# Moving the second-last batch's FFN down projection, second residual and its statistics earlier, the projection's first half into the end of the last round

A Trainium2 kernel in raw Bass, reviewed for correctness before it was run.

## The reference

~~~python
import numpy as np
import jax
import jax.numpy as jnp
def _softmax(x, axis=-1):
    return jax.nn.softmax(x, axis=axis)
def _gelu(x):
    return jax.nn.gelu(x, approximate=True)
def _silu(x):
    return jax.nn.silu(x)
def _sigmoid(x):
    return jax.nn.sigmoid(x)
def _layernorm(x, axis=-1, eps=1e-05):
    m = jnp.mean(x, axis=axis, keepdims=True)
    v = jnp.var(x, axis=axis, keepdims=True)
    return (x - m) / jnp.sqrt(v + eps)
def _scatter_add(tgt, idx, src, axis=0):
    return tgt.at[idx].add(src)
def _segment_sum(src, seg, n):
    return jax.ops.segment_sum(src, seg, n)
kernel_name = 'mk_seq_postln_d1_jaxref_r8_d8bcbc'
def setup_inputs(seed: int=0):
    np.random.seed(seed)
    _w = jnp.asarray
    def _L0_attn_setup():
        import jax, jax.numpy as jnp
        import numpy as np
        NUM_HEADS = 16
        key = jax.random.key(seed)
        ks = jax.random.split(key, 5)
        B, S, D = (2, 256, 128)
        q = jax.random.normal(ks[0], (B, S, D), dtype=jnp.float32)
        k = jax.random.normal(ks[1], (B, S, D), dtype=jnp.float32)
        v = jax.random.normal(ks[2], (B, S, D), dtype=jnp.float32)
        in_w = jax.random.normal(ks[3], (3 * D, D), dtype=jnp.float32) * 0.02
        qkv_bias = jnp.zeros((3 * D,), dtype=jnp.float32)
        out_w = jax.random.normal(ks[4], (D, D), dtype=jnp.float32) * 0.02
        out_b = jnp.zeros((D,), dtype=jnp.float32)
        return {'q': q, 'k': k, 'v': v, 'in_w': in_w, 'qkv_bias': qkv_bias, 'out_w': out_w, 'out_b': out_b}
    _L0_attn_in = _L0_attn_setup()
    def _L0_ffn_setup():
        import jax, jax.numpy as jnp
        import numpy as np
        DIM = 128
        HIDDEN = 384
        SCALE = 1.0 / 127.0
        def _dequant(w_int, dtype):
            return w_int.astype(dtype) * jnp.asarray(SCALE, dtype)
        key = jax.random.key(seed)
        k_x, k_g, k_u, k_d = jax.random.split(key, 4)
        x = jax.random.normal(k_x, (4, 256, DIM), dtype=jnp.float32)
        w_gate = jax.random.randint(k_g, (HIDDEN, DIM), -127, 128, dtype=jnp.int32)
        w_up = jax.random.randint(k_u, (HIDDEN, DIM), -127, 128, dtype=jnp.int32)
        w_down = jax.random.randint(k_d, (DIM, HIDDEN), -127, 128, dtype=jnp.int32)
        return {'x': x, 'w_gate': w_gate, 'w_up': w_up, 'w_down': w_down}
    _L0_ffn_in = _L0_ffn_setup()
    _d = {'L0_attn_q': _L0_attn_in['q'], 'L0_attn_k': _L0_attn_in['k'], 'L0_attn_v': _L0_attn_in['v'], 'L0_attn_in_w': _L0_attn_in['in_w'], 'L0_attn_qkv_bias': _L0_attn_in['qkv_bias'], 'L0_attn_out_w': _L0_attn_in['out_w'], 'L0_attn_out_b': _L0_attn_in['out_b'], 'L0_ffn_w_gate': _L0_ffn_in['w_gate'], 'L0_ffn_w_up': _L0_ffn_in['w_up'], 'L0_ffn_w_down': _L0_ffn_in['w_down']}
    _x0 = _d['L0_attn_q']
    _d['L0_attn_q'] = jax.random.normal(jax.random.fold_in(jax.random.key(seed), 1), (8, 512, 128), dtype=_x0.dtype)
    del _x0
    return _d
def reference(L0_attn_q, L0_attn_k, L0_attn_v, L0_attn_in_w, L0_attn_qkv_bias, L0_attn_out_w, L0_attn_out_b, L0_ffn_w_gate, L0_ffn_w_up, L0_ffn_w_down):
    def _L0_attn_ref(q, k, v, in_w, qkv_bias, out_w, out_b):
        import jax, jax.numpy as jnp
        import numpy as np
        NUM_HEADS = 16
        B, S, D = q.shape
        H = NUM_HEADS
        hd = D // H
        scaling = float(hd) ** 0.5
        qkv = q @ in_w.T + qkv_bias
        qp, kp, vp = jnp.split(qkv, 3, axis=-1)
        def to_heads(t):
            return t.reshape(B, S, H, hd).transpose(0, 2, 1, 3)
        qh, kh, vh = (to_heads(qp), to_heads(kp), to_heads(vp))
        scores = jnp.einsum('bhsd,bhtd->bhst', qh, kh) / scaling
        weights = jax.nn.softmax(scores, axis=-1)
        out = jnp.einsum('bhst,bhtd->bhsd', weights, vh)
        out = out.transpose(0, 2, 1, 3).reshape(B, S, D)
        net = out @ out_w.T + out_b
        return net
    def _L0_ffn_ref(x, w_gate, w_up, w_down):
        import jax, jax.numpy as jnp
        import numpy as np
        DIM = 128
        HIDDEN = 384
        SCALE = 1.0 / 127.0
        def _dequant(w_int, dtype):
            return w_int.astype(dtype) * jnp.asarray(SCALE, dtype)
        wg = _dequant(w_gate, x.dtype)
        wu = _dequant(w_up, x.dtype)
        wd = _dequant(w_down, x.dtype)
        gate = jnp.einsum('bsd,hd->bsh', x, wg)
        up = jnp.einsum('bsd,hd->bsh', x, wu)
        h = jax.nn.silu(gate) * up
        return jnp.einsum('bsh,dh->bsd', h, wd)
    x = L0_attn_q
    x = _layernorm(x + _L0_attn_ref(x, L0_attn_k, L0_attn_v, L0_attn_in_w, L0_attn_qkv_bias, L0_attn_out_w, L0_attn_out_b), axis=-1)
    x = _layernorm(x + _L0_ffn_ref(x, L0_ffn_w_gate, L0_ffn_w_up, L0_ffn_w_down), axis=-1)
    return x
_drawn_inputs = setup_inputs
def setup_inputs(seed=0):
    import zlib
    import numpy as np
    out = dict(_drawn_inputs(seed))
    spreads = {'L0_attn_qkv_bias': (0.0, 0.1), 'L0_attn_out_b': (0.0, 0.1)}
    factors = {'L0_attn_in_w': 8.0}
    for name, (base, spread) in spreads.items():
        noise = np.random.default_rng([zlib.crc32(name.encode()), seed]).standard_normal(out[name].shape)
        drawn = base * np.exp(spread * noise) if base else spread * noise
        out[name] = jnp.asarray(drawn.astype(out[name].dtype))
    for name, factor in factors.items():
        out[name] = (out[name] * factor).astype(out[name].dtype)
    return out
~~~

## The kernel before

This version passed the check below.

Parts that the change does not touch are left out, as marked.

~~~python
from contextlib import ExitStack
import numpy as np
import concourse.bass as bass
from concourse import mybir
ALU = mybir.AluOpType
ACT = mybir.ActivationFunctionType
AX = mybir.AxisListType
F32 = mybir.dt.float32
BF16 = mybir.dt.bfloat16
I32 = mybir.dt.int32
P = 128
H = 16
HD = 8
G = 4
J = H // G
NT = 4
EPS = 1e-5
WEIGHT_SCALE = 1.0 / 127.0
PRODUCTS = 6
ROWS = HD * PRODUCTS
SHIFT_ROW = 96
SCORE_ROWS = 96
BANKS = 3
OROWS = 32
TWO_ONES = float(np.uint32(0x3F803F80).view(np.float32))
def transformer_layer(nc, x, in_w, qkv_bias, out_w, out_b, w_gate, w_up, w_down, out):
    B, S, D = x.shape
    HID = w_gate.shape[0]
    C = HID // P
    assert D == P and S == NT * P and HID == C * P and D == H * HD
    SCALING = float(HD) ** 0.5
    q_scratch = nc.dram_tensor("q_scratch", (B, P, PRODUCTS, S), BF16, kind="Internal").ap()
    k_scratch = nc.dram_tensor("k_scratch", (B, P, PRODUCTS, S), BF16, kind="Internal").ap()
    o_scratch = nc.dram_tensor("o_scratch", (B, H, OROWS, S), F32, kind="Internal").ap()
    r_scratch = nc.dram_tensor("r_scratch", (B, H, S), F32, kind="Internal").ap()
# ... lines 36 to 39 left out
    with ExitStack() as ctx:
        def sb(name, shape, dt=F32):
            return ctx.enter_context(nc.sbuf_tensor(name, shape, dt))
        def psum(name, shape):
            return ctx.enter_context(nc.psum_tensor(name, shape, F32))
        def sem(name):
            return ctx.enter_context(nc.semaphore(name))
# ... lines 47 to 175 left out
        LAST = B - 1
        EARLY = 2 * 16 - G * NT // 2
# ... lines 178 to 198 left out
        CATCH_UP_TURNS = (2, 6, 9, 13)
# ... lines 200 to 203 left out
        UP_BANKS = (2, 0, 1)
        def rows(half):
            return (2 * half, 2 * half + 1), slice(2 * half * P, 2 * (half + 1) * P)
        def rounds(eng, batch_round):
# ... lines 208 to 215 left out
        def _(sp):
# ... lines 217 to 331 left out
            for half in range(2):
                ts = slice(2 * half, 2 * half + 2)
                sp.wait_ge(result_made, LAST + half + 1)
                sp.dma_start(out_rows[LAST, :, ts, :], result[:, ts, :]).then_inc(result_stored, 16)
            sp.wait_ge(result_stored, 16 * (B + 1))
        @block.tensor
        def _(pe):
            pe.wait_ge(ident_made, 1)
            def keep_warm(count, bank):
                for _ in range(count):
                    pe.matmul(bank[:, 0:P], ident[:, :], ident[:, :], start=True, stop=True)
            def turn_ffn_weights():
                for w in range(3):
# ... lines 345 to 347 left out
                    for c in range(C):
                        last = pe.transpose(ps_b[:, w, c * P:(c + 1) * P], w_deq[:, w, c, :], ident[:, :])
                    last.then_inc(w_transposed, 1)
            def turn_x(n, bank=ps_m):
                pe.wait_ge(x_loaded, 16 * n + 16)
                for t in range(NT):
                    last = pe.transpose(bank[:, t * P:(t + 1) * P], x_in[:, t, :], ident[:, :])
                last.then_inc(xT_made, 1)
            def project_q(n, bank):
                pe.wait_ge(xT_kept, n + 1)
# ... lines 358 to 360 left out
            def project_v(bank):
                for t in range(NT):
                    last = pe.matmul(bank[:, t * P:(t + 1) * P], xT[:, t * P:(t + 1) * P], wT[:, 2, :],
                                     start=True, stop=True)
                last.then_inc(v_made, 1)
            def score_a(i, ahead, t, j, tile, before):
                g = ahead % G
                a = 16 * (G * i + ahead) + 4 * t + j
                free = a - since(tile, before) + 1
                if not isinstance(free, int) or free > 0:
                    pe.wait_ge(a_reduced, free)
                pe.matmul(ps_a[:, tile % BANKS, :], q_stack[0:SCORE_ROWS, g, j, t * P:(t + 1) * P],
                          k_stack[0:SCORE_ROWS, g, j, :], start=True, stop=True).then_inc(a_scored, 1)
            def wait_stack(i, ahead):
                pe.wait_ge(stack_filled[ahead % G], 32 * (i + ahead // G) + 32)
            def score_b(i, g, t, j):
                tile = 4 * (NT * g + t) + j
                free = 64 * i + tile - since(tile, 64) + 1
                if not isinstance(free, int) or free > 0:
                    pe.wait_ge(exp_done, free)
                pe.matmul(ps_b[:, tile % BANKS, :], k_stack[:, g, j, t * P:(t + 1) * P], q_stack[:, g, j, :],
                          start=True, stop=True).then_inc(b_scored, 1)
            def weigh_values(i, slot):
                g, t = slot // NT, slot % NT
                pe.wait_ge(exp_done, 4 * (16 * i + slot) + 4)
                if t == 0:
                    pe.wait_ge(v_filled, G * i + g + 1)
                    if not is_first(i):
                        if exists(i, g + 1):
                            split_of(i, g + 1)
                        else:
                            pe.wait_ge(o_kept, G * i + g)
                    elif g >= 1:
                        pe.wait_ge(o_kept, g)
                    else:
                        pe.wait_ge(q_kept, 6)
                for j in range(J):
                    last = pe.matmul(ps_o[OROWS * j:OROWS * j + OROWS, :], v_ones[:, g, t, j, :],
                                     probs[:, t % 2, j, :], start=(t == 0), stop=(t == NT - 1))
                last.then_inc(pv_done, 1)
            def turn_shift(i, ahead, bank):
                pe.wait_ge(a_reduced, 16 * (G * i + ahead) + 16)
                pe.transpose(bank[0:J * NT, 0:P], neg_max[:, ahead % 2, :], ident[:, :]).then_inc(shift_turned, 1)
            def project_out(ts, bank):
                for t in ts:
                    last = pe.matmul(bank[:, t * P:(t + 1) * P], oT_norm[:, t * P:(t + 1) * P], wT[:, 3, :],
                                     start=True, stop=True)
                last.then_inc(out_made, 1)
            def turn_x1(ts, bank):
                for t in ts:
                    last = pe.transpose(bank[:, t * P:(t + 1) * P], x1[:, t, :], ident[:, :])
                last.then_inc(x1T_made, 1)
            def gate(c, cols, bank):
                pe.matmul(bank[:, cols], gateT[:, c * P:(c + 1) * P], x1T[:, cols], start=True, stop=True
                          ).then_inc(gate_made, 1)
            def up(c, cols, bank):
                pe.matmul(bank[:, cols], upT[:, c * P:(c + 1) * P], x1T[:, cols], start=True, stop=True
                          ).then_inc(up_made, 1)
            def turn_outputs(g):
                pe.wait_ge(o_kept, G * LAST + g + 1)
                pe.wait_ge(a_reduced, 16 * G * B)
                if g >= 2:
                    pe.wait_ge(hidden_done, C * (LAST - 1) + UP_BANKS.index(g % BANKS) + 1)
                for t in range(NT):
                    last = pe.transpose(ps_a[:, g % BANKS, t * P:(t + 1) * P], o_raw[:, g % 2, t * P:(t + 1) * P],
                                        ident[:, :])
                last.then_inc(o_turned, 1)
            def down(half, bank):
                for t in (2 * half, 2 * half + 1):
                    for c in range(C):
                        last = pe.matmul(bank[:, t * P:(t + 1) * P], hidden[:, c, t * P:(t + 1) * P],
                                         downT[:, c, :], start=(c == 0), stop=(c == C - 1))
                last.then_inc(down_made, 1)
            turn_x(0)
            pe.wait_ge(w_loaded, 16)
            for c in range(2):
                last = pe.transpose(ps_b[:, 0, c * P:(c + 1) * P], in_w_sb[:, c, :], ident[:, :])
            last.then_inc(w_transposed, 1)
            pe.wait_ge(out_w_loaded, 16)
            pe.transpose(ps_b[:, 1, 0:P], in_w_sb[:, 2, :], ident[:, :])
            pe.transpose(ps_b[:, 1, P:2 * P], out_w_sb[:, :], ident[:, :]).then_inc(w_transposed, 1)
            pe.wait_ge(w_ready, 1)
            project_q(0, ps_a[:, 0, :])
            project_k(0, ps_a[:, 1, :])
            turn_x(1)
            pe.wait_ge(w_ready, 2)
            project_v(ps_a[:, 2, :])
            turn_ffn_weights()
            project_q(1, ps_o[:, :])
            project_k(1, ps_m[:, :])
            pe.wait_ge(w_ready, 5)
            project_v(ps_b[:, 0, :])
            pe.wait_ge(v_kept, 1)
            for a in range(EARLY):
                if a == 4:
                    turn_x(2, ps_b[:, 1, :])
                if a == 8:
                    pe.wait_ge(q_kept, 4)
# ... lines 459 to 465 left out
                if a == 16:
                    turn_shift(0, 0, ps_b[:, 2, :])
            pe.wait_ge(v_kept, 2)
            pe.wait_ge(xT_kept, 3)
            def split_of(i, ahead):
                pe.wait_ge(shift_split, 2 * (G * i + ahead) + 2)
            def misc(i, slot):
# ... lines 473 to 480 left out
                if slot == 1 and rest:
                    if v_ahead:
                        pe.wait_ge(v_kept, i + 2)
                    else:
                        up_taken(i - 2, C - 1)
                    pe.wait_ge(hidden_done, C * (i - 2) + C)
                    down(0, ps_m)
                if slot == 2 and rest:
                    pe.wait_ge(y2_made, 2 * (i - 2) + 1)
                    down(1, ps_m)
                if slot == 3 and proj:
                    if rest:
                        pe.wait_ge(y2_made, 2 * (i - 1))
                    else:
                        pe.wait_ge(v_kept, i + 2)
# ... lines 496 to 498 left out
                if slot == 5 and post:
                    if proj:
                        pe.wait_ge(q_kept, 2 * (i + 2) + 2)
                    else:
                        pe.wait_ge(y2_made, 2 * (i - 1))
                    pe.wait_ge(o_normed, i)
                    project_out(range(NT), ps_m)
# ... lines 506 to 509 left out
                        split_of(i, 2)
                    project_k(i + 2, ps_m[:, :])
                whole_bank = slice(0, S)
                if slot == 8 and post:
                    if proj:
                        pe.wait_ge(k_kept, 2 * (i + 2) + 2)
                    pe.wait_ge(x1_made, i)
                    turn_x1(range(NT), ps_m)
                if is_last(i):
                    c = (slot - 9) // 2
                    if slot in (9, 11, 13):
                        if c == 0:
                            pe.wait_ge(x1T_kept, i)
                        else:
                            pe.wait_ge(gated_done, C * n + c)
                        gate(c, whole_bank, ps_m)
                    if slot in (10, 12, 14):
                        if c == 0:
                            pe.wait_ge(a_reduced, 16 * G * B)
                        else:
                            pe.wait_ge(o_rows_made, c)
                        up(c, whole_bank, ps_a[:, UP_BANKS[c], :])
                    if slot in (8, 9, 13):
                        turn_outputs((8, 9, 13).index(slot))
                    return
                if slot == 9 and post:
                    pe.wait_ge(x1T_kept, i)
                    gate(0, whole_bank, ps_m)
                if slot == 10 and post:
                    pe.wait_ge(gated_done, C * n + 1)
                    up(0, whole_bank, ps_m)
                if slot == 12 and post:
                    up_taken(n, 0)
                    gate(1, whole_bank, ps_m)
                if slot == 13 and post:
                    pe.wait_ge(gated_done, C * n + 2)
                    up(1, whole_bank, ps_m)
                if slot == 14 and post:
                    up_taken(n, 1)
                    gate(2, whole_bank, ps_m)
                if slot == 15 and post:
                    pe.wait_ge(gated_done, C * n + 3)
                    up(2, whole_bank, ps_m)
            def up_taken(n, c):
                pe.wait_ge(up_kept, C * n + c + 1)
            def batch_round(i):
                before = {0: 0, 1: 6 * 16}.get(i, 64) if isinstance(i, int) else 64
                for slot in range(G * NT):
                    g, t = slot // NT, slot % NT
                    if t == 0:
                        pe.wait_ge(shift_filled[g], 32 * i + 32)
                    for j in range(J):
                        for ahead, query, head, tile in tiles_of(i, slot, j):
                            if query == 0 and head == 0:
                                wait_stack(i, ahead)
                            score_a(i, ahead, query, head, tile, before)
                        score_b(i, g, t, j)
                        if j == 1:
                            if slot > 0:
                                weigh_values(i, slot - 1)
                            elif not isinstance(i, int) or i > 0:
                                weigh_values(i - 1, G * NT - 1)
                            if is_first(i) and slot in CATCH_UP_TURNS:
                                ahead = CATCH_UP_TURNS.index(slot) + 1
                                split_of(i, ahead - 1)
                                if ahead == 1:
                                    pe.wait_ge(k_kept, 6)
                                turn_shift(i, ahead, ps_m)
                    if t == 0 and not is_first(i) and exists(i, g + 1):
                        pe.wait_ge(o_kept, G * i + g)
                        turn_shift(i, g + 1, ps_o)
                    misc(i, slot)
            rounds(pe, batch_round)
            weigh_values(LAST, G * NT - 1)
            turn_outputs(G - 1)
            keep_warm(4, ps_b[:, 0, :])
            pe.wait_ge(o_rows_made, G)
            pe.wait_ge(hidden_done, C * LAST)
            for half, bank in enumerate((ps_o, ps_a[:, 1, :])):
                for t in rows(half)[0]:
                    last = pe.transpose(bank[:, t * P:(t + 1) * P], o_rows[:, t, :], ident[:, :])
                last.then_inc(o_rows_turned, 1)
            keep_warm(3, ps_b[:, 0, :])
            for half, bank in enumerate((ps_a[:, 2, :], ps_m)):
                pe.wait_ge(o_rows_kept, half + 1)
                project_out(rows(half)[0], bank)
            for half in range(2):
                down(half, ps_a[:, half, :])
            for half, bank in enumerate((ps_o, ps_m)):
                pe.wait_ge(x1_made, LAST + half + 1)
                turn_x1(rows(half)[0], bank)
                if half == 0:
                    keep_warm(2, ps_b[:, 0, :])
            for half in range(2):
                cols = rows(half)[1]
                pe.wait_ge(x1T_kept, LAST + half + 1)
                for c in range(C):
                    if half:
                        pe.wait_ge(gated_done, C * LAST + c + 1)
                    gate(c, cols, ps_b[:, c, :])
                    if half:
                        pe.wait_ge(hidden_done, C * LAST + c + 1)
                    elif c == 0:
                        pe.wait_ge(y2_made, 2 * LAST)
                    up(c, cols, ps_a[:, c, :])
            for half, bank in enumerate((ps_o, ps_m)):
                pe.wait_ge(hidden_done, C * (LAST + half) + C)
                down(half, bank)
        @block.scalar
        def _(act):
            with nc.allow_non_contiguous_dma(reason="a bias per partition, 384 numbers once"):
                act.dma_start(bias_col[:, :], qkv_bias.rearrange("(c p) -> p c", p=P)).then_inc(bias_loaded, 16)
            bias_2d = qkv_bias.rearrange("(a n) -> a n", a=1)
            act.dma_start(v_bias[:, :], bias_2d[:, 2 * P:3 * P].to_broadcast([P, P])).then_inc(bias_loaded, 16)
            act.dma_start(o_bias[:, :], out_b.rearrange("(a n) -> a n", a=1).to_broadcast([P, P])
                          ).then_inc(bias_loaded, 16)
            def keep_weights(w, dst, src):
                act.wait_ge(w_transposed, w + 1)
                act.copy(dst, src).then_inc(w_ready, 1)
            def keep_xT(n, bank=ps_m[:, :]):
                act.wait_ge(xT_made, n + 1)
                if not isinstance(n, int) or n >= 1:
                    act.wait_ge(v_made, n)
                act.copy(xT[:, :], bank).then_inc(xT_kept, 1)
            def keep_q(n, bank):
                act.wait_ge(q_made, n + 1)
                if not isinstance(n, int) or n >= 1:
                    act.wait_ge(q_stored, 48 * n)
# ... lines 638 to 653 left out
            def exponentials(i, slot, j):
                s = 16 * i + slot
                act.wait_ge(b_scored, 4 * s + j + 1)
                if j == 0 and (not isinstance(s, int) or s >= 2):
                    act.wait_ge(pv_done, s - 1)
                act.activation(probs[:, slot % 2, j, :], ps_b[:, (4 * slot + j) % BANKS, :], ACT.Exp
                               ).then_inc(exp_done, 1)
            def keep_o(i, g):
                act.wait_ge(pv_done, NT * (G * i + g) + NT)
                if isinstance(i, int) and i == LAST and g >= 2:
                    act.wait_ge(o_turned, g - 1)
                elif not isinstance(i, int) or G * i + g >= 2:
                    act.wait_ge(o_stored[g % 2], 16 * (2 * i + g // 2))
                act.copy(o_raw[:, g % 2, :], ps_o[:, :]).then_inc(o_kept, 1)
# ... lines 668 to 675 left out
            def keep_up(n, c):
                act.wait_ge(up_made, C * n + c + 1)
                if not isinstance(n, int) or C * n + c >= 1:
                    act.wait_ge(hidden_done, C * n + c)
                act.copy(up_rows[:, :], ps_m[:, :]).then_inc(up_kept, 1)
            keep_xT(0)
            keep_weights(0, wT[:, 0:2, :].rearrange("p c n -> p (c n)"), ps_b[:, 0, 0:2 * P])
            act.wait_ge(bias_loaded, 48)
            act.mul(bias_q[:, :], bias_col[:, 0:1], 1.0 / SCALING).then_inc(bias_q_made, 1)
            keep_weights(1, wT[:, 2:4, :].rearrange("p c n -> p (c n)"), ps_b[:, 1, 0:2 * P])
            act.wait_ge(bias_q_made, 1)
            keep_q(0, ps_a[:, 0, :])
            keep_k(0, ps_a[:, 1, :])
            keep_v(0, ps_a[:, 2, :])
            keep_xT(1)
            keep_weights(2, gateT[:, :], ps_b[:, 0, 0:C * P])
            keep_weights(3, upT[:, :], ps_b[:, 1, 0:C * P])
            keep_weights(4, downT[:, :, :].rearrange("p c n -> p (c n)"), ps_b[:, 2, 0:C * P])
            keep_q(1, ps_o[:, :])
            keep_v(1, ps_b[:, 0, :])
            keep_k(1, ps_m[:, :])
            keep_xT(2, ps_b[:, 1, :])
# ... lines 698 to 730 left out
            for half, bank in enumerate((ps_o, ps_a[:, 1, :])):
                cols = rows(half)[1]
                act.wait_ge(o_rows_turned, half + 1)
                act.wait_ge(out_made, LAST)
                act.copy(oT_norm[:, cols], bank[:, cols]).then_inc(o_rows_kept, 1)
            for half, bank in enumerate((ps_o, ps_m)):
                cols = rows(half)[1]
                act.wait_ge(x1T_made, LAST + half + 1)
                act.copy(x1T[:, cols], bank[:, cols]).then_inc(x1T_kept, 1)
            for half in range(2):
                cols = rows(half)[1]
# ... lines 742 to 746 left out
        def _(dve):
# ... lines 748 to 773 left out
            def reciprocals(n):
# ... lines 775 to 777 left out
                dve.reciprocal(recips[:, :], sums[:, :]).then_inc(recip_done, 1)
            def moments(y, norm, ts, done):
                for t in ts:
                    last = dve.bn_stats(norm[0][:, t, :], y[:, t, :])
                last.then_inc(done, 1)
            def aggregate(norm, ts, aggregated):
                for t in ts:
                    last = dve.bn_aggr(norm[1][:, t, :], norm[0][:, t, :])
                last.then_inc(aggregated, 1)
            def normalize(dst, y, norm, ts, done):
                for t in ts:
                    last = dve.tensor_scalar(dst[:, t, :], y[:, t, :], norm[1][:, t, 0:1], norm[3][:, t:t + 1],
                                             ALU.subtract, ALU.mult)
                last.then_inc(done, 1)
            def residual_1(ts, bank):
                dve.tensor_tensor(y1[:, ts[0]:ts[-1] + 1, :], bank.rearrange("p (t n) -> p t n", n=P),
                                  x_biased[:, ts[0]:ts[-1] + 1, :], ALU.add).then_inc(y1_made, 1)
            def gate_product(n, c, t, bank, out):
                dve.wait_ge(tanh_done, C * n + c + 1)
                if not isinstance(n, int) or C * n + c >= 1:
                    dve.wait_ge(hidden_done, C * n + c)
                dve.scalar_tensor_tensor(out=out, in0=t, scalar=1.0, in1=bank, op0=ALU.add, op1=ALU.mult
                                         ).then_inc(gated_done, 1)
            def residual_2(n, half, bank):
                dve.wait_ge(down_made, 2 * n + half + 1)
                ts = slice(2 * half, 2 * half + 2)
                dve.tensor_tensor(y2[:, ts, :], bank[:, 2 * half * P:2 * (half + 1) * P]
                                  .rearrange("p (t n) -> p t n", t=2), x1[:, ts, :], ALU.add
                                  ).then_inc(y2_made, 1)
            def finish_rows(n):
                dve.wait_ge(rstd2_ready, n + 1)
                if not isinstance(n, int) or n >= 1:
                    dve.wait_ge(result_stored, 16 * n)
                normalize(result, y2, norm2, range(NT), result_made)
            def gate_and_up(n, c):
                dve.wait_ge(up_made, C * n + c + 1)
                dve.wait_ge(gated_done, C * n + c + 1)
                dve.wait_ge(down_made, 2 * n)
                dve.tensor_tensor(hidden[:, c, :], gated[:, :], ps_a[:, UP_BANKS[c], :], ALU.mult).then_inc(hidden_done, 1)
            def finish_heads(g):
                dve.wait_ge(o_turned, g + 1)
                turned = ps_a[:, g % BANKS, :].rearrange("p (t j r) -> p t j r", t=NT, j=J)
                dve.reciprocal(recip_cols[:, g, :, :], turned[:, :, :, HD]).then_inc(recip_cols_made, 1)
                dve.wait_ge(recip_cols_made, g + 1)
# ... lines 822 to 831 left out
            for a in range(EARLY):
                maxima(0, a // 16, a // 4 % 4, a % 4, a)
                if a == 16:
                    split_shift(0, 0, ps_b[:, 2, :])
            def batch_round(i):
                rest, post, v_ahead, proj = whole(i)
                for slot in range(G * NT):
# ... lines 839 to 842 left out
                    if slot in (2, 3) and rest:
                        residual_2(i - 2, slot - 2, ps_m)
                    if slot in (4, 5) and rest:
                        if slot == 4:
                            dve.wait_ge(y2_made, 2 * (i - 1))
                        moments(y2, norm2, rows(slot - 4)[0], y2_stats)
                    if slot == 6 and post:
                        dve.wait_ge(out_made, i)
# ... lines 851 to 859 left out
                    if slot == 9 and rest:
                        dve.wait_ge(y2_stats, 2 * (i - 1))
                    take(0)
                    if slot == 9 and rest:
                        aggregate(norm2, range(NT), y2_mv)
                    if slot == 7 and post:
                        aggregate(norm1, range(NT), y1_mv)
                    take(1)
                    if is_first(i) and slot in CATCH_UP_TURNS:
# ... lines 869 to 872 left out
                        if slot == 9:
                            dve.wait_ge(x1T_made, LAST)
                            dve.tensor_copy(x1T[:, :], ps_m[:, :]).then_inc(x1T_kept, 1)
                        if slot in (11, 13, 15):
                            gate_and_up(LAST - 1, (11, 13, 15).index(slot))
                    gates = (10, 12, 14) if is_last(i) else (10, 13, 15)
                    if slot in gates and post:
                        gate_product(i - 1, gates.index(slot), tanh[:, :], ps_m[:, :], gated[:, :])
                    take(2)
                    if slot == 6 and post:
                        dve.wait_ge(y1_made, i)
                        moments(y1, norm1, range(NT), y1_stats)
                    late = t == 0 and not is_first(i) and exists(i, g + 1)
                    if late and slot == 8:
                        split_shift(i, g + 1, ps_o)
                    take(3)
                    if late and slot != 8:
                        split_shift(i, g + 1, ps_o)
                    if isinstance(i, int) and i == LAST:
                        if slot == 9:
                            finish_heads(0)
                        if slot in (10, 14):
                            finish_heads((10, 14).index(slot) + 1)
            rounds(dve, batch_round)
            finish_heads(G - 1)
            dve.wait_ge(x_bias_added, B)
            for half, bank in enumerate((ps_a[:, 2, :], ps_m)):
                ts, cols = rows(half)
                dve.wait_ge(out_made, LAST + half + 1)
                residual_1(ts, bank[:, cols])
                dve.wait_ge(y1_made, LAST + half + 1)
                moments(y1, norm1, ts, y1_stats)
                dve.wait_ge(y1_stats, LAST + half + 1)
                aggregate(norm1, ts, y1_mv)
            for half in range(2):
                ts, cols = rows(half)
                dve.wait_ge(down_made, 2 * (LAST - 1) + half + 1)
                residual_2(LAST - 1, half, ps_a[:, half, :])
            dve.wait_ge(y2_made, 2 * LAST)
            for half in range(2):
                dve.wait_ge(rstd1_ready, LAST + half + 1)
                normalize(x1, y1, norm1, rows(half)[0], x1_made)
            for half in range(2):
                moments(y2, norm2, rows(half)[0], y2_stats)
            dve.wait_ge(y2_stats, 2 * LAST)
            aggregate(norm2, range(NT), y2_mv)
            def gate_and_up_half(half, c):
                cols = rows(half)[1]
                n = C * (LAST + half)
                if c < C:
                    dve.wait_ge(tanh_done, n + c + 1)
                    dve.scalar_tensor_tensor(out=probs[:, 1, c, cols], in0=probs[:, 0, c, cols], scalar=1.0,
                                             in1=ps_b[:, c, cols], op0=ALU.add, op1=ALU.mult
                                             ).then_inc(gated_done, 1)
                if c > 0:
                    dve.wait_ge(up_made, n + c)
                    dve.wait_ge(gated_done, n + c)
                    dve.tensor_tensor(hidden[:, c - 1, cols], probs[:, 1, c - 1, cols], ps_a[:, c - 1, cols],
                                      ALU.mult).then_inc(hidden_done, 1)
            for half in range(2):
                for c in range(C + 1):
                    gate_and_up_half(half, c)
            dve.wait_ge(result_made, LAST)
            for half, bank in enumerate((ps_o, ps_m)):
                ts = rows(half)[0]
                residual_2(LAST, half, bank)
                dve.wait_ge(y2_made, 2 * LAST + half + 1)
                moments(y2, norm2, ts, y2_stats)
                dve.wait_ge(y2_stats, 2 * LAST + half + 1)
                aggregate(norm2, ts, y2_mv)
                if half:
                    dve.wait_ge(result_stored, 16 * LAST)
                    dve.wait_ge(rstd2_ready, B)
                    normalize(result, y2, norm2, rows(0)[0], result_made)
            dve.wait_ge(rstd2_ready, B + 1)
            normalize(result, y2, norm2, rows(1)[0], result_made)
        @block.gpsimd
        def _(pool):
# ... lines 951 to 971 left out
            def lay_values(i, ahead):
                g = ahead % G
                cols = slice(J * HD * g, J * HD * (g + 1))
                pool.wait_ge(v_kept, i + ahead // G + 1)
                pool.tensor_tensor(v_ones[:, g, :, :, 0:HD],
                                   v_rows[:, :, cols].rearrange("p t (j d) -> p t j d", j=J),
                                   v_bias[:, cols].rearrange("p (o j d) -> p o j d", o=1, j=J)
                                   .to_broadcast([P, NT, J, HD]), ALU.add).then_inc(v_filled, 1)
            def add_out_bias(n):
# ... lines 981 to 986 left out
            def divide_o(n):
# ... lines 988 to 991 left out
                pool.tensor_tensor(oT_norm[:, :], oT[:, :], recip_rows[:, :], ALU.mult).then_inc(o_normed, 1)
            def inverse_deviation(n, norm, aggregated, var_ready, ready, tiles=range(NT)):
                _, mean_var, var_eps, rstd = norm
                ts = slice(tiles[0], tiles[-1] + 1)
                pool.wait_ge(aggregated, n + 1)
                pool.tensor_tensor(var_eps[:, ts], mean_var[:, ts, 1], eps[:, ts], ALU.add).then_inc(var_ready, 1)
                pool.wait_ge(var_ready, n + 1)
                pool.tensor_tensor(rstd[:, ts], var_eps[:, ts], minus_half[:, ts], ALU.pow).then_inc(ready, 1)
            def multiply_up(n, c):
                pool.wait_ge(gated_done, C * n + c + 1)
                pool.wait_ge(up_kept, C * n + c + 1)
                if c == 0 and (not isinstance(n, int) or n >= 1):
                    pool.wait_ge(down_made, 2 * n)
                pool.tensor_tensor(hidden[:, c, :], gated[:, :], up_rows[:, :], ALU.mult).then_inc(hidden_done, 1)
            for g in range(G):
                lay_values(0, g)
# ... lines 1008 to 1010 left out
            def batch_round(i):
                rest, post, v_ahead, proj = whole(i)
                for g in range(G):
                    if g == 0 and rest:
                        multiply_up(i - 2, 2)
                    if exists(i, g + 3) and not (is_first(i) and g == 0):
                        pool.wait_ge(pv_done, NT * (G * i + g))
                        lay_values(i, g + 3)
                    if g == 0 and post:
                        add_out_bias(i - 1)
                    if g == 1:
                        if post:
                            divide_o(i - 1)
                        if proj:
                            split_parts(i + 2, q_full, q_rest, q_parts, q_kept, q_chain)
                        if post:
                            inverse_deviation(i - 1, norm1, y1_mv, var1_ready, rstd1_ready)
                    if g == 2 and proj:
                        split_parts(i + 2, k_full, k_rest, k_parts, k_kept, k_chain)
                    if g == 2 and rest:
                        inverse_deviation(i - 2, norm2, y2_mv, var2_ready, rstd2_ready)
                    if isinstance(i, int) and i == LAST:
                        if g == 2:
                            add_out_bias(i)
                    elif g == 2 and post:
                        multiply_up(i - 1, 0)
                    elif g == 3 and post:
                        multiply_up(i - 1, 1)
            rounds(pool, batch_round)
            for half in range(2):
                inverse_deviation(LAST + half, norm1, y1_mv, var1_ready, rstd1_ready, rows(half)[0])
            inverse_deviation(LAST - 1, norm2, y2_mv, var2_ready, rstd2_ready)
            pool.wait_ge(rstd2_ready, LAST)
            pool.wait_ge(result_stored, 16 * (LAST - 1))
            for t in range(NT):
                last = pool.tensor_scalar(result[:, t, :], y2[:, t, :], norm2[1][:, t, 0:1], norm2[3][:, t:t + 1],
                                          ALU.subtract, ALU.mult)
            last.then_inc(result_made, 1)
            for half in range(2):
                inverse_deviation(LAST + half, norm2, y2_mv, var2_ready, rstd2_ready, rows(half)[0])
_INS = ['L0_attn_q', 'L0_attn_in_w', 'L0_attn_qkv_bias', 'L0_attn_out_w', 'L0_attn_out_b',
        'L0_ffn_w_gate', 'L0_ffn_w_up', 'L0_ffn_w_down']
def kernel(**inputs):
    import numpy as _np
    import concourse.bacc as _bacc
    from concourse import mybir as _mybir
    from concourse.bass_utils import run_bass_kernel_spmd as _run
    nc = _bacc.Bacc("TRN2", target_bir_lowering=False, num_devices=1)
    arrays, args = {}, []
    for name in _INS:
        a = _np.ascontiguousarray(inputs[name])
        arrays[f"in_{name}_dram"] = a
        args.append(nc.dram_tensor(f"in_{name}_dram", a.shape, _mybir.dt.from_np(a.dtype), kind="ExternalInput").ap())
    shape = inputs['L0_attn_q'].shape
    out = nc.dram_tensor("out_0_dram", shape, _mybir.dt.from_np(_np.dtype('float32')), kind="ExternalOutput").ap()
    transformer_layer(nc, *args, out)
    r = _run(nc, [arrays], core_ids=[0])
    return r.results[0]["out_0_dram"]
~~~

## The change

The down projection of batch `LAST - 1` used to run in the tail, after the last batch's output projection. It now starts at slot 15 of the last round in `ps_m`. Its second half fills PE gaps around `turn_outputs(G - 1)` in `ps_b[:, 0, :]`, taking the place of warming matmuls. The Vector engine adds the residual and takes the layer-norm moments correspondingly earlier, and GpSimd computes that batch's inverse deviation first, so the tail's critical path is shorter.

~~~diff
--- before.py
+++ after.py
@@ -425,13 +425,15 @@
                     last = pe.transpose(ps_a[:, g % BANKS, t * P:(t + 1) * P], o_raw[:, g % 2, t * P:(t + 1) * P],
                                         ident[:, :])
                 last.then_inc(o_turned, 1)
             def down(half, bank):
-                for t in (2 * half, 2 * half + 1):
+                down_tiles(rows(half)[0], bank).then_inc(down_made, 1)
+            def down_tiles(ts, bank):
+                for t in ts:
                     for c in range(C):
                         last = pe.matmul(bank[:, t * P:(t + 1) * P], hidden[:, c, t * P:(t + 1) * P],
                                          downT[:, c, :], start=(c == 0), stop=(c == C - 1))
-                last.then_inc(down_made, 1)
+                return last
             turn_x(0)
             pe.wait_ge(w_loaded, 16)
             for c in range(2):
                 last = pe.transpose(ps_b[:, 0, c * P:(c + 1) * P], in_w_sb[:, c, :], ident[:, :])
@@ -530,8 +532,11 @@
                             pe.wait_ge(o_rows_made, c)
                         up(c, whole_bank, ps_a[:, UP_BANKS[c], :])
                     if slot in (8, 9, 13):
                         turn_outputs((8, 9, 13).index(slot))
+                    if slot == 15:
+                        pe.wait_ge(hidden_done, C * LAST)
+                        down(0, ps_m)
                     return
                 if slot == 9 and post:
                     pe.wait_ge(x1T_kept, i)
                     gate(0, whole_bank, ps_m)
@@ -580,27 +585,28 @@
                         turn_shift(i, g + 1, ps_o)
                     misc(i, slot)
             rounds(pe, batch_round)
             weigh_values(LAST, G * NT - 1)
+            down_tiles((2,), ps_b[:, 0, :])
             turn_outputs(G - 1)
-            keep_warm(4, ps_b[:, 0, :])
+            down_tiles((3,), ps_b[:, 0, :]).then_inc(down_made, 1)
             pe.wait_ge(o_rows_made, G)
-            pe.wait_ge(hidden_done, C * LAST)
             for half, bank in enumerate((ps_o, ps_a[:, 1, :])):
                 for t in rows(half)[0]:
                     last = pe.transpose(bank[:, t * P:(t + 1) * P], o_rows[:, t, :], ident[:, :])
                 last.then_inc(o_rows_turned, 1)
             keep_warm(3, ps_b[:, 0, :])
             for half, bank in enumerate((ps_a[:, 2, :], ps_m)):
                 pe.wait_ge(o_rows_kept, half + 1)
+                pe.wait_ge(y2_made, 2 * (LAST - 1) + 1)
                 project_out(rows(half)[0], bank)
-            for half in range(2):
-                down(half, ps_a[:, half, :])
+            keep_warm(0, ps_b[:, 1, :])
             for half, bank in enumerate((ps_o, ps_m)):
                 pe.wait_ge(x1_made, LAST + half + 1)
                 turn_x1(rows(half)[0], bank)
                 if half == 0:
                     keep_warm(2, ps_b[:, 0, :])
+            pe.wait_ge(y2_made, 2 * LAST)
             for half in range(2):
                 cols = rows(half)[1]
                 pe.wait_ge(x1T_kept, LAST + half + 1)
                 for c in range(C):
@@ -608,10 +614,8 @@
                         pe.wait_ge(gated_done, C * LAST + c + 1)
                     gate(c, cols, ps_b[:, c, :])
                     if half:
                         pe.wait_ge(hidden_done, C * LAST + c + 1)
-                    elif c == 0:
-                        pe.wait_ge(y2_made, 2 * LAST)
                     up(c, cols, ps_a[:, c, :])
             for half, bank in enumerate((ps_o, ps_m)):
                 pe.wait_ge(hidden_done, C * (LAST + half) + C)
                 down(half, bank)
@@ -893,9 +897,18 @@
                             finish_heads(0)
                         if slot in (10, 14):
                             finish_heads((10, 14).index(slot) + 1)
             rounds(dve, batch_round)
+            dve.wait_ge(down_made, 2 * (LAST - 1) + 1)
+            residual_2(LAST - 1, 0, ps_m)
             finish_heads(G - 1)
+            dve.wait_ge(down_made, 2 * LAST)
+            residual_2(LAST - 1, 1, ps_b[:, 0, :])
+            dve.wait_ge(y2_made, 2 * LAST)
+            for half in range(2):
+                moments(y2, norm2, rows(half)[0], y2_stats)
+            dve.wait_ge(y2_stats, 2 * LAST)
+            aggregate(norm2, range(NT), y2_mv)
             dve.wait_ge(x_bias_added, B)
             for half, bank in enumerate((ps_a[:, 2, :], ps_m)):
                 ts, cols = rows(half)
                 dve.wait_ge(out_made, LAST + half + 1)
@@ -904,19 +917,10 @@
                 moments(y1, norm1, ts, y1_stats)
                 dve.wait_ge(y1_stats, LAST + half + 1)
                 aggregate(norm1, ts, y1_mv)
             for half in range(2):
-                ts, cols = rows(half)
-                dve.wait_ge(down_made, 2 * (LAST - 1) + half + 1)
-                residual_2(LAST - 1, half, ps_a[:, half, :])
-            dve.wait_ge(y2_made, 2 * LAST)
-            for half in range(2):
                 dve.wait_ge(rstd1_ready, LAST + half + 1)
                 normalize(x1, y1, norm1, rows(half)[0], x1_made)
-            for half in range(2):
-                moments(y2, norm2, rows(half)[0], y2_stats)
-            dve.wait_ge(y2_stats, 2 * LAST)
-            aggregate(norm2, range(NT), y2_mv)
             def gate_and_up_half(half, c):
                 cols = rows(half)[1]
                 n = C * (LAST + half)
                 if c < C:
@@ -1036,11 +1040,11 @@
                         multiply_up(i - 1, 0)
                     elif g == 3 and post:
                         multiply_up(i - 1, 1)
             rounds(pool, batch_round)
+            inverse_deviation(LAST - 1, norm2, y2_mv, var2_ready, rstd2_ready)
             for half in range(2):
                 inverse_deviation(LAST + half, norm1, y1_mv, var1_ready, rstd1_ready, rows(half)[0])
-            inverse_deviation(LAST - 1, norm2, y2_mv, var2_ready, rstd2_ready)
             pool.wait_ge(rstd2_ready, LAST)
             pool.wait_ge(result_stored, 16 * (LAST - 1))
             for t in range(NT):
                 last = pool.tensor_scalar(result[:, t, :], y2[:, t, :], norm2[1][:, t, 0:1], norm2[3][:, t:t + 1],
~~~

## The check

The check is the build for the chip, then a run in the instruction-level simulator with its race detector on. The run must end, and the outputs must be finite and agree with the reference within bounds. The ways it can end:

A. it passes
B. a data race: two accesses to the same memory (SBUF, PSUM or DRAM) that nothing orders, a PSUM bank conflict among them
C. a semaphore race: a wait that different increments can meet, or an increment or clear that is not ordered with a wait and can change what the wait sees
D. deadlock or hang: instructions wait on each other for ever, whether the build finds the cycle, the simulator stops, or the run times out
E. NaN or inf turns up in an output or on the way
F. wrong values: finite, but they differ from the reference by more than the check allows
G. a read of memory that was never written or still holds another tile's data, or an access out of bounds
H. the build refuses the kernel: no space, an operand or instruction that the hardware rules do not allow, or a check of the builder such as low-precision accumulation
I. the chip stops the program with an error

## The review, before the run

Constants: B = 8, LAST = 7, C = 3, G = NT = 4.

**First half, `down(0, ps_m)` at slot 15.** PE waits `hidden_done` >= 21. Batch 6 brings the count from 18 to 21 through `gate_and_up` at DVE slots 11, 13 and 15. The 21st increment waits for `gated_done` >= 21, which itself follows tanh. So both readers of the last gate in `ps_m` have finished, and `hidden` is complete. Safe.

**Deadlock at that wait.** DVE's third `gate_and_up` needs `up_made` 21 (PE slot 14), the slot 14 gate product and `down_made` 12. None of these needs PE beyond slot 15's misc. ACT's tanh lines are not shown; a cycle would need that tanh to stand behind the last `keep_o`, which is unlikely.

**`ps_m` afterwards.** `residual_2(LAST - 1, 0, ps_m)` waits `down_made` 13. PE reaches `project_out(..., ps_m)` only after `pe.wait_ge(y2_made, 2 * (LAST - 1) + 1)`, which is 13: twelve from batches 0 to 5 plus this one. Ordered.

**Second half in `ps_b[:, 0, :]`.** `weigh_values(LAST, 15)` waits `exp_done` 512, so every exponential has left the bank. Tiles 2 and 3 are closed groups, one after the other, so the start flag clears no open sum. The increment on tile 3's last matmul covers tile 2, because PE completes in order. DVE waits `down_made` 14 and reads columns 256:512.

**The next writer of that bank.** `keep_warm(3, ps_b[:, 0, :])` was kept from the old tail, where nobody read the bank. It writes columns 0:128. The last PE wait before it is `pe.wait_ge(o_rows_made, G)`, met inside `finish_heads(G - 1)`. In DVE's program that call comes before `residual_2(LAST - 1, 1, ps_b[:, 0, :])`.

Once `o_rows_made` reaches 4, PE runs four transposes and then the warming matmuls. At the same time DVE reads 256 columns of the same bank. Neither waits for the other. The y2 wait added to PE comes after `keep_warm(3)` and asks only for 13, while this read produces 14. `pe.wait_ge(y2_made, 2 * LAST)` is later still.

The columns are disjoint, so no value is overwritten. However, the Trainium skill's page "PSUM — Partial Sum Buffer" says that a TensorE write and a VectorE read in the same bank and quadrant collide even at different columns. The kernel follows that rule elsewhere. The half 1 `gate(c, cols, ps_b[:, c, :])` waits for `gated_done` although half 0 used other columns, and `down(1, ps_m)` waits for `y2_made` in the same way. This site lacks such a wait and deserves the least trust.

**Other warming matmuls.** `keep_warm(2, ps_b[:, 0, :])` follows `x1_made` 8, which DVE gives after the residual, so it is ordered. `keep_warm(0, ...)` emits nothing.

**`ps_a` and `ps_o` in the tail.** Bank 1 takes the `o_rows` transposes; its former reader is covered by the earlier `hidden_done` 21. `turn_outputs(3)` has its own wait for bank 0. Bank 2 and `ps_o` are covered by `o_rows_made` and `o_kept`. The later `up` writes are covered by `o_rows_made`, `o_rows_kept` and `x1_made`. Safe.

**SBUF and counts.** `x1` is read by both residuals before `normalize(x1, ...)` in DVE order, with `dve.wait_ge(y2_made, 2 * LAST)` between them. `y2_stats` reaches 14 and `y2_mv` 7, which is what `inverse_deviation(LAST - 1, norm2, ...)` waits for. Putting that call first on GpSimd is consistent with DVE's new order, and the aggregate does not depend on GpSimd's tail. `hidden` is overwritten only after DVE has seen `down_made` 14.

**Shapes, build, numerics.** `down_tiles` returns the instruction that `down` and the tile 3 call increment on. Tile indices and columns match the old ones, and the arithmetic is unchanged.

Chances: A 0.19, B 0.73, C 0.01, D 0.03, E 0.01, F 0.01, G 0.01, H 0.005, I 0.005.

Forecast: B

## The result

The version failed with a data race.

~~~text
PsumBankConflict: PSUM bank conflict (core 0): DVE READ(ps_b) and the earlier PE WRITE(ps_b) both use PSUM bank 0, partitions 0-31, and nothing orders them: the earlier instruction is PE instruction #1866 and engine DVE is only synchronized with PE instructions through #1859. Two engines may not access one 2048-byte PSUM bank within the same 32-partition quadrant at the same time, reads included and whether or not their bytes overlap (here partitions 0-127 on PE and 0-127 on DVE): the bank is one single-ported RAM per partition and the hardware does not arbitrate. On trn2 the NEFF runs to completion and NRT reports TRAINIUM_NC_ERROR_TYPE_PSUM_COLLISION (NRT_EXEC_COMPLETED_WITH_ERR, code 1004), a colliding read can return corrupted data and a colliding Activation or DVE write is mostly dropped; measured for every pairing of a PE write, an Activation read or write and a DVE read or write in one block, clean across quadrants and across banks. Order the two with a semaphore wait, or put them on different banks. (neuron-cc's scheduler fences such pairs, in a pass concourse does not run; Tile serializes the accesses to each PSUM bank.)
Prior Instruction I-3038 :  PE Matmult out=[dt.float32@ps_b_set:[[1536, 128], [1, 128]]] in=[dt.float32@ident_set:[[128, 128], [1, 128]], dt.float32@ident_set:[[128, 128], [1, 128]]] start_tensor_calc=True stop_tensor_calc=True tile_size=(128, 128) tile_position=(0, 0) 
Current Instruction I-5483 : DVE TensorTensor wait:S[down_made]>=14 out=[dt.float32@y2_set+256:[[512, 128], [1, 256]]] in=[dt.float32@ps_b_set+256:[[1536, 128], [1, 256]], dt.float32@x1_set+256:[[512, 128], [1, 256]]] op=AluOpType.add  update:S[y2_made]++1
~~~

## The repair

A later version passed the same check. Against the failing version:

~~~diff
--- before.py
+++ after.py
@@ -588,29 +588,28 @@
             weigh_values(LAST, G * NT - 1)
             down_tiles((2,), ps_b[:, 0, :])
             turn_outputs(G - 1)
             down_tiles((3,), ps_b[:, 0, :]).then_inc(down_made, 1)
             pe.wait_ge(o_rows_made, G)
             for half, bank in enumerate((ps_o, ps_a[:, 1, :])):
                 for t in rows(half)[0]:
                     last = pe.transpose(bank[:, t * P:(t + 1) * P], o_rows[:, t, :], ident[:, :])
                 last.then_inc(o_rows_turned, 1)
-            keep_warm(3, ps_b[:, 0, :])
+            keep_warm(3, ps_b[:, 2, :])
             for half, bank in enumerate((ps_a[:, 2, :], ps_m)):
                 pe.wait_ge(o_rows_kept, half + 1)
                 pe.wait_ge(y2_made, 2 * (LAST - 1) + 1)
                 project_out(rows(half)[0], bank)
-            keep_warm(0, ps_b[:, 1, :])
             for half, bank in enumerate((ps_o, ps_m)):
                 pe.wait_ge(x1_made, LAST + half + 1)
                 turn_x1(rows(half)[0], bank)
                 if half == 0:
-                    keep_warm(2, ps_b[:, 0, :])
+                    keep_warm(2, ps_b[:, 2, :])
             pe.wait_ge(y2_made, 2 * LAST)
             for half in range(2):
                 cols = rows(half)[1]
                 pe.wait_ge(x1T_kept, LAST + half + 1)
                 for c in range(C):
                     if half:
                         pe.wait_ge(gated_done, C * LAST + c + 1)
                     gate(c, cols, ps_b[:, c, :])
                     if half:
~~~

## Which parts matter

Each of these was run through the same check:

- only the part of the repair at lines 597 to 597 (from `keep_warm(3, ps_b[:, 0, :])`) of the failing version: passed the check
- only the part of the repair at lines 602 to 602 (from `keep_warm(0, ps_b[:, 1, :])`) of the failing version: failed with a data race, as before
- only the part of the repair at lines 607 to 607 (from `keep_warm(2, ps_b[:, 0, :])`) of the failing version: failed with a data race, as before

## Why

**The fault.** Two lines use PSUM bank 0 of `ps_b` with nothing between them. The change added `residual_2(LAST - 1, 1, ps_b[:, 0, :])` on the Vector engine. It left `keep_warm(3, ps_b[:, 0, :])` on the Tensor engine as it was. In the passing version, that second residual read `ps_a[:, 1, :]`, so no engine read bank 0 of `ps_b` while the warming matmuls ran.

**Tensor engine order.** PE issues `down_tiles((3,), ps_b[:, 0, :]).then_inc(down_made, 1)`, which makes `down_made` 14 (two for each of batches 0 to 6). It then waits `pe.wait_ge(o_rows_made, G)`, issues four transposes into `ps_o` and `ps_a[:, 1, :]`, and issues three warming matmuls into columns 0 to 127 of bank 0.

**Vector engine order.** DVE runs `finish_heads(G - 1)`, waits for `down_made` 14 and reads columns 256 to 511 of bank 0. That wait orders the read after the down matmuls. Nothing orders it against the warming matmuls that PE issues next.

The first later PE wait on `y2_made` is `2 * (LAST - 1) + 1` = 13. It stands after `keep_warm(3, ...)`, and this read is what raises the count to 14. The wait on `2 * LAST` = 14 is further down.

**The message.** The prior instruction multiplies `ident_set` by `ident_set` into 128 columns at the start of `ps_b`, which is the form of a `keep_warm` matmul. The current one waits on `down_made` >= 14 and reads 256 columns at offset 256. DVE is synchronised through PE instruction #1859 and the conflict is with #1866. If #1859 is the last matmul of tile 3 and waits take no number, four transposes are #1860 to #1863 and the three warming matmuls are #1864 to #1866. The numbering rule is not shown, so which of the three it was stays open.

**What removes it.** The edit to `keep_warm(3, ps_b[:, 2, :])` passed on its own. Warming now writes bank 2, which no other engine uses at that point. `weigh_values(LAST, G * NT - 1)` has already waited for `exp_done` 4 * 127 + 4 = 512, so the last exponentials have left all three banks. With that edit alone, the next user of bank 2 is `gate(2, ...)` on PE itself; in the full repair it is `keep_warm(2, ps_b[:, 2, :])`, also on PE.

The next writer of bank 0 in the full repair is `gate(0, ...)`, behind `pe.wait_ge(y2_made, 2 * LAST)`. This is a cure and not a silencing: the two engines no longer share a bank in that window, and nothing reads what the warming matmuls write.

**What does not matter.** Removing `keep_warm(0, ps_b[:, 1, :])` alone failed as before; with a count of 0 its loop emits nothing. Moving `keep_warm(2, ...)` alone also failed as before. That call stands after `pe.wait_ge(x1_made, LAST + half + 1)` with half 0. DVE raises that count in `normalize(x1, ...)`, after its own `dve.wait_ge(y2_made, 2 * LAST)`, so it was already ordered behind the read.

**Other repair.** Putting `pe.wait_ge(y2_made, 2 * LAST)` before `keep_warm(3, ...)` would order the pair too, by making PE stand idle. Not run.

**Not settled.** The producer of `o_rows_made` lies in lines left out, so how closely the two accesses meet in time cannot be read from the text. The report establishes only that no synchronisation orders them.

## On a chip

Yes, if the two accesses overlap in time. The Trainium skill's page "PSUM — Partial Sum Buffer" reports that a TensorE write and a VectorE read in one bank and quadrant raise `PSUM_COLLISION` even at disjoint columns; the run ends with status 1004 and the reader mostly gets wrong data, which here would go into `y2` of batch `LAST - 1`. No run on a chip is shown for this kernel.

## The review in hindsight

The forecast was right and named the pair that the tool reported. The deciding step was to follow bank 0 past its new writer to the next one: "`keep_warm(3, ps_b[:, 0, :])` was kept from the old tail, where nobody read the bank." It then compared the `y2_made` counts, 13 for the wait and 14 for the read, and found the 13 wait placed after the warming matmuls.

Treating disjoint columns as no defence closed the argument, since the conflict is by bank and quadrant. Clearing `keep_warm(2, ...)` through `x1_made` and `keep_warm(0, ...)` as empty agrees with the runs of single parts.

One statement went further than the visible code: that `o_rows_made` is "met inside `finish_heads(G - 1)`". The increment is not in the printed lines. The conclusion needed less: that `o_rows_made` does not reach 4 only after the read. The Vector engine's tail after the read is printed and holds no such increment, and no other PE wait before the warming matmuls could order them after the read.

## What to carry to other kernels

When a change gives a PSUM bank its first reader in a stretch of code, list every instruction that writes that bank there, including warming matmuls whose output nobody uses. For each write after the new read's producer that the reader has not itself waited for, find a wait whose count cannot be reached before that read has finished, and check that it stands before the write. Disjoint columns do not separate two engines: ordering must hold per bank and 32-partition quadrant, or the filler must go to a bank that no other engine is using.
